# A change to a kernel

A Trainium2 kernel in raw Bass. Each change is traced through the code before it is run; then its result is given, and at the end why.

## The inputs

From the reference program:

~~~python
kernel_name = 'mk_flamingo_gated_d2_seqx_r4_80f387'
~~~

The reference program's inputs, by name, type and shape:

~~~text
x: float32 [8, 112, 512]
ctx_2048: float32 [8, 375, 512]
g_xattn: float32 [2]
g_ffn: float32 [2]
L0_xattn_decay: float32 []
L0_xattn_W_in: float32 [512, 512]
L0_xattn_b_in: float32 [512]
L0_xattn_W_out: float32 [512, 512]
L0_xattn_b_out: float32 [512]
L0_xattn_gamma: float32 [512]
L0_xattn_beta: float32 [512]
L0_ffn_router_w: float32 [32, 512]
L0_ffn_gate_w: float32 [32, 192, 512]
L0_ffn_up_w: float32 [32, 192, 512]
L0_ffn_down_w: float32 [32, 512, 192]
L1_xattn_W_fc: float32 [512, 512]
L1_xattn_b_fc: float32 [512]
L1_xattn_W_q: float32 [512, 512]
L1_xattn_b_q: float32 [512]
L1_xattn_W_k: float32 [512, 512]
L1_xattn_b_k: float32 [512]
L1_xattn_W_v: float32 [512, 512, 1, 1]
L1_xattn_b_v: float32 [512]
L1_ffn_w_router: float32 [2, 512]
L1_ffn_w_fc: float32 [2, 2048, 512]
L1_ffn_w_proj: float32 [2, 512, 2048]
~~~

## The kernel

This version passes the check below. Parts that the changes do not touch are left out, as marked.

~~~python
from contextlib import ExitStack
import numpy as np
import concourse.bass as bass
from concourse import mybir
F32 = mybir.dt.float32
BF16 = mybir.dt.bfloat16
I32 = mybir.dt.int32
U32 = mybir.dt.uint32
ACT = mybir.ActivationFunctionType
ALU = mybir.AluOpType
AX = mybir.AxisListType
B, S, T, D = 8, 112, 375, 512
N = B * S
P = 128
KD = D // P
E0, TOP, I0 = 32, 4, 192
# ... lines 17 to 22 stand in the diff
NB0 += NB0 % 2
NB1 = (N + E1 * (P - 1)) // P
IH = I0 // 2
CH = 512
# ... lines 27 to 33 stand in the diff
A_X = 0
A_K = A_X + B * D
A_V = A_K + B * KD * T
A_W = A_V + 3 * B * D
A_WFC, A_WQ, A_WK, A_WV = (A_W + i * KD * D for i in range(4))
A_SUP = A_WV + KD * D
A_C = A_SUP + KD * T
A_Z = A_C + 2 * KD * D
# ... lines 42 to 50 stand in the diff
A_XT1 = A_K + RW1
A_Y1 = A_XT1 + NB1 * D
A_L1 = A_Y1 + NB1 * D
def build(nc, x_in, ctx_in, wfc_in, wq_in, wk_in, wv_in, win_in, wout_in, cols_in, gamma_in, beta_in,
          bout_in, bv_in, rw0_in, rw1_in, gu_in, dn_in, ch_in, ident_in, sel_in, iota_in, tri_in, ones_in, out):
    h0_dram = nc.dram_tensor("h0_rows", [N, D], F32, kind="Internal").ap()
    y0_dram = nc.dram_tensor("y0_slots", [NB0 * P, D], F32, kind="Internal").ap()
# ... lines 58 to 60 left out
    with ExitStack() as ctx:
        def sb(name, shape, dt=F32):
            return ctx.enter_context(nc.sbuf_tensor(name, shape, dt))
        def sem(name):
            return ctx.enter_context(nc.semaphore(name))
        arena = sb("arena", [P, A_END])
        def at(off, words, parts=P):
            return arena[0:parts, off:off + words]
        x = at(A_X, B * D, S).rearrange("p (b d) -> p b d", b=B)
        ctxk = at(A_K, B * KD * T).rearrange("p (b k t) -> p b k t", b=B, k=KD)
        vals = at(A_V, 3 * B * D, TC).rearrange("p (c d) -> p c d", d=D)
        wfc, wq, wk, wv = (at(a, KD * D).rearrange("p (k d) -> p k d", k=KD) for a in (A_WFC, A_WQ, A_WK, A_WV))
        sup = at(A_SUP, KD * T).rearrange("p (k t) -> p k t", k=KD)
        w_in = at(A_C, KD * D).rearrange("p (k d) -> p k d", k=KD)
        w_out = at(A_C + KD * D, KD * D).rearrange("p (k d) -> p k d", k=KD)
        z = at(A_Z, B * D, S).rearrange("p (b d) -> p b d", b=B)
        hT = at(A_HT, KD * N).rearrange("p (k n) -> p k n", k=KD)
        gamma = at(A_FREE, D, S)
# ... lines 79 to 85 stand in the diff
        prod_rows = [at(A_HT + (3 + i) * T, T) for i in range(2)]
        summ = at(A_HT + 5 * T, D, B)
        lg0 = at(A_C + RW0, B * E0, S).rearrange("p (b e) -> p b e", b=B)
        lg1 = at(A_C + RW0, B * E1, S).rearrange("p (b e) -> p b e", b=B)
# ... lines 90 to 93 left out
        ident = sb("ident", [P, P])
        cols = sb("cols", [P, NCOL])
        gates = sb("gates", [P, 8])
        rw0 = sb("rw0", [P, KD * E0])
        rw1 = sb("rw1", [P, KD * E1])
        stats = sb("stats", [S, B, 6])
        mv = sb("mv", [S, B, 2])
        veps = sb("veps", [S, B])
        mhalf = sb("mhalf", [S, B])
        rstd = sb("rstd", [S, B])
        uT = sb("uT", [P, KD, B])
        s1T = sb("s1T", [P, KD, B])
        bC = sb("bC", [P, KD])
        lidx = sb("lidx", [P, NB0], U32)
        slot_u = sb("slot_u", [S, B * TOP], U32)
        wt = sb("wt", [S, B * TOP])
# ... lines 110 to 124 stand in the diff
        sems = {n: sem(n) for n in names}
        q = type("Sems", (), sems)
        block = ctx.enter_context(nc.Block())
        def dispatch_views(E, C, NB):
            pairs = B * C
            off = [A_Z]
            def take(words, parts=S):
                a = off[0]
                off[0] += words
                assert off[0] <= A_FREE
# ... lines 135 to 157 left out
            v["qm"] = take(pairs * NB // 2).bitcast(BF16).rearrange("p (c j) -> p c j", j=NB)
            v["q2"] = take(pairs * NB).bitcast(BF16).rearrange("p (c a j) -> p c a j", a=2, j=NB)
            v["cmp"] = v["rm"].rearrange("p c r -> p (c r)")[0:1, 0:NB * E].rearrange("p (j e) -> p j e", e=E)
            v["cmp_ok"] = NB * E <= pairs * P
            return v
        disp0 = dispatch_views(E0, TOP, NB0)
# ... lines 164 to 166 left out
            return [at(off + i * words, words, parts) for i in range(2)]
        xg = pair(A_Z, D)
        xT = [a.rearrange("p (k n) -> p k n", k=KD) for a in pair(A_Z + 2 * D, D)]
        sg = pair(A_Z + 4 * D, I0)
# ... lines 171 to 183 stand in the diff
        refT = at(A_REF, KD * N).rearrange("p (k n) -> p k n", k=KD)
        qT = at(A_QT, KD * N).rearrange("p (k n) -> p k n", k=KD)
        xT1 = at(A_XT1, NB1 * D).rearrange("p (j k n) -> p j k n", j=NB1, k=KD)
        y1 = at(A_Y1, NB1 * D).rearrange("p (j d) -> p j d", j=NB1)
# ... lines 188 to 191 left out
        g1 = [at(A_RING[0] - 8 * D + i * D, D, S) for i in range(8)]
        assert A_L1 + 6 * CH + 2 * D <= A_W
        gx0, gx1, gf0, gf1 = (gates[0:S, i:i + 1] for i in range(4))
        @block.sync
        def _(sp):
            def load(dst, src, s):
                sp.dma_start(dst, src).then_inc(s, 16)
# ... lines 199 to 206 stand in the diff
                load(ctxk[:, b], ctx_in[b].rearrange("p (k t) -> p k t", k=KD), q.ld_ctx)
            load(w_in, win_in.rearrange("p (k d) -> p k d", k=KD), q.ld_sum)
            load(w_out, wout_in.rearrange("p (k d) -> p k d", k=KD), q.ld_sum)
            load(gamma, gamma_in, q.ld_sum)
            load(beta, beta_in, q.ld_sum)
            load(bout, bout_in, q.ld_sum)
            load(sel, sel_in.rearrange("p (b s) -> p b s", b=B), q.ld_sum)
            load(ident[:], ident_in, q.ld_small)
            load(rw0[:], rw0_in, q.ld_small)
            load(rw1[:], rw1_in, q.ld_small)
            load(wq, wq_in.rearrange("p (k d) -> p k d", k=KD), q.ld_small)
            sp.wait_ge(q.sum_mm, 1)
            load(iota, iota_in[:, 0:P], q.ld_cst)
            load(tile_no, iota_in[0:S, P:P + B * TOP], q.ld_cst)
            load(tri, tri_in, q.ld_cst)
            load(ones_b, ones_in, q.ld_cst)
# ... lines 223 to 229 stand in the diff
                dst = at(A_RING[slot] + GU, 2 * D, IH)
# ... lines 231 to 252 stand in the diff
            def load_chunk(c, slot, s):
                for a in range(4):
                    w = RW1 // 4
                    sp.dma_start(at(A_CH[slot] + a * w, w), ch_in[c, :, a * w:(a + 1) * w]).then_inc(s, 16)
            sp.wait_ge(q.ref_ev, 16)
            sp.wait_ge(q.rt_mm, B)
            sp.wait_ge(q.x_based, 2 * B)
            def stage_qk(b, par):
                s = (q.qk0_landed, q.qk1_landed)[par]
                sp.dma_start(kb[par], ctxk[:, bass.ds(b, 1)].rearrange("p b k t -> p (b k) t")).then_inc(s, 16)
                sp.dma_start(qb[par], qT[:, :, bass.ds(b * S, S)]).then_inc(s, 16)
            stage_qk(0, 0)
            stage_qk(1, 1)
# ... lines 266 to 274 stand in the diff
                sp.dma_start(h1_dram[t * S:(t + 1) * S, :], z[:, t]).then_inc(q.h_stored1, 16)
            chunk_landed = (q.c0_landed, q.c1_landed)
            for c in range(NCH):
                sp.wait_ge(chunk_landed[c % 2], 64 * (c // 2 + 1))
                sp.sem_inc(q.ch_ready, 1)
                if c >= 1 and c + 1 < NCH:
                    sp.wait_ge(q.d1_mm, NB1 * c)
                    load_chunk(c + 1, (c + 1) % 2, chunk_landed[(c + 1) % 2])
            for j in range(NB1):
                sp.wait_ge(q.y1_ev, NB1 * (NCH - 1) + j + 1)
                sp.dma_start(y1_dram[j * P:(j + 1) * P, :], y1[:, j]).then_inc(q.y1_done, 16)
            for t in range(B):
                sp.wait_ge(q.out_ready, t + 1)
                sp.dma_start(out_rows[:, t], x[:, t]).then_inc(q.out_stored, 16)
            sp.wait_ge(q.out_stored, 16 * B)
        @block.gpsimd
        def _(pool):
# ... lines 292 to 298 left out
            for t in range(B):
                pool.tensor_tensor(x[:, t], x[:, t], beta, ALU.add).then_inc(q.x_based, 1)
            root(1)
            root(2)
            landed = (q.x0_landed, q.x1_landed)
            def token_column(j, par):
                pool.tensor_copy(idxb[:, par:par + 1], lidx[:, bass.ds(j, 1)]).then_inc(q.lidx_copied, 1)
            def gather(par, bufs, rows):
                pool.indirect_dma_start(out=bufs[par], out_offset=None, in_=rows,
                                        in_offset=bass.IndirectOffsetOnAxis(ap=idxb[:, par:par + 1], axis=0)
                                        ).then_inc(landed[par], 16)
            pool.wait_ge(q.list_ready, 1)
# ... lines 311 to 315 left out
            with pool.Fori(1, NB0 // 2) as i:
                for par in range(2):
# ... lines 318 to 320 left out
                    pool.sem_inc(q.idx_seen, 1)
                    gather(par, xg, h0_dram)
            gath = [q.gath0, q.gath1, q.gath2, q.gath3, q.gath4, q.gath5, q.gath6, q.gath7]
            pool.wait_ge(q.y0_stored, 16 * (NB0 // 2))
            pool.wait_ge(q.y1_stored, 16 * (NB0 // 2))
            for n in range(B * TOP):
                if n >= 8:
                    pool.wait_ge(q.comb_done, n - 7)
# ... lines 329 to 333 left out
            for t in range(B):
                pool.tensor_tensor(x[:, t], x[:, t], bv, ALU.add).then_inc(q.x_based, 1)
            root(4)
            pool.wait_ge(q.list_ready, 2)
            pool.wait_ge(q.h_stored1, 16 * B)
            for j in range(NB1):
# ... lines 340 to 343 left out
                pool.wait_ge(q.lidx_copied, NB0 + j + 1)
                gather(par, xg1, h1_dram)
            pool.wait_ge(q.y1_done, 16 * NB1)
            for t in range(B):
                pool.indirect_dma_start(out=g1[t], out_offset=None, in_=y1_dram,
                                        in_offset=bass.IndirectOffsetOnAxis(ap=slot_u[:, t:t + 1], axis=0)
# ... lines 350 to 356 stand in the diff
                bank = [0, 1, 2, 3, 4, 5, 0, 1, 2, 3, 4]
                for n in range(11):
                    act.wait_ge(q.kv_mm, b * 11 + (n + 1))
                    src = ps[:, bank[n], 0:T]
                    if n < KD:
                        ins = act.activation(sup[:, n], src, ACT.Relu, bias=cols[:, C_BFC + n:C_BFC + n + 1])
                    elif n < 2 * KD:
                        m = n - KD
                        if m == 0:
                            act.wait_ge(q.u_done, b * KD + KD)
                        ins = act.activation(ctxk[:, bass.ds(b, 1), m].rearrange("p b t -> p (b t)"), src,
                                             ACT.Identity, bias=cols[:, C_BK + m:C_BK + m + 1])
# ... lines 369 to 375 stand in the diff
            with act.Fori(2, 5) as b:
                kv(b)
# ... lines 378 to 385 stand in the diff
                act.activation(sg[par], ps[:, 2 + par, 0:I0], ACT.Silu).then_inc(q.silu_done, 1)
            def y_out(j, par, i):
                act.wait_ge(q.d_mm, j + 2)
                if i is not None:
                    act.wait_ge(stored[par], i * 16)
                act.activation(yb[par], ps[:, 6 + par, :], ACT.Copy).then_inc(q.y_ev, 1)
                act.wait_ge(q.y_ev, j + 1)
                act.dma_start(y0_dram[bass.ds(j * P, P), :], yb[par]).then_inc(stored[par], 16)
# ... lines 394 to 398 left out
            with act.Fori(2, NB0 // 2) as i:
                for par in range(2):
                    silu(i * 2 + par, par)
# ... lines 402 to 407 stand in the diff
                dst = (refT if n < 8 else qT)[:, m, half * 448:half * 448 + 448]
# ... lines 409 to 421 stand in the diff
            act.activation(wt[:, 0:B], disp1["m8"][:, :, 0:1].rearrange("p b k -> p (b k)"), ACT.Exp
                           ).then_inc(q.eexp_ready, 1)
            def l1(c, j):
                s = c * NB1 + j
                act.wait_ge(q.u1_mm, s + 1)
                act.activation(hf[j % 2], ps[:, j % 2, :], ACT.Copy, scale=0.5).then_inc(q.half_done, 1)
# ... lines 428 to 435 left out
            with act.Fori(1, NCH) as c:
# ... lines 437 to 441 left out
        def _(pe):
            def kv(b):
                bank = [0, 1, 2, 3, 4, 5, 0, 1, 2, 3, 4]
                last = [7, 8, 9, 10, 11, 6]
                first = isinstance(b, int) and b == 0
                for n in range(11):
                    if n >= 6:
                        pe.wait_ge(q.kv_ev, b * 11 + (n - 5))
                    elif not first:
                        pe.wait_ge(q.kv_ev, b * 11 + (last[n] - 11))
                    for k in range(KD):
                        if n < KD:
                            o = ps[:, bank[n], 0:T]
# ... lines 455 to 460 stand in the diff
                                m = n - KD
                                o, w, r = ps[:, bank[n], 0:T], wk[:, k, m * P:(m + 1) * P], sup[:, k]
                            else:
                                c = n - 2 * KD
                                o, w, r = ps[0:TC, bank[n], :], sup[:, k, c * TC:(c + 1) * TC], wv[:, k]
                        ins = pe.matmul(o, w, r, start=(k == 0), stop=(k == KD - 1))
                    ins.then_inc(q.kv_mm, 1)
            def summary():
                pe.wait_ge(q.ld_sum, 96)
                pe.wait_ge(q.u_done, KD * B)
# ... lines 471 to 502 left out
            def ranks(n, v, E):
# ... lines 504 to 506 left out
                for t in range(B - 1):
                    ins = pe.matmul(ps[0:S, 6, (t + 1) * E:B * E].rearrange("p (b e) -> p b e", e=E), ones_b[:, 0:S],
                                    mm[:, t:t + 1].to_broadcast([S, B - 1 - t, E]), start=False, stop=(t == B - 2))
# ... lines 510 to 512 left out
            def token_list(n, v, pairs, NB):
                pe.wait_ge(q.ready_r, n + 1)
                for c in range(pairs):
# ... lines 516 to 522 stand in the diff
            pe.wait_ge(q.ld_ctx, 16 * (B - 2))
            summary()
            with pe.Fori(2, 4) as b:
# ... lines 526 to 538 stand in the diff
                if not isinstance(j, int) or j >= 2:
                    pe.wait_ge(q.t_ev, j - 1)
                for k in range(KD):
                    ins = pe.transpose(ps[:, par, k * P:(k + 1) * P], xg[par][:, k * P:(k + 1) * P], ident[:])
                ins.then_inc(q.t_mm, 1)
            pe.sem_inc(q.d_mm, 1)
            def blk_up(j, par, off):
                pe.wait_ge(q.t_ev, j + 1)
                if not isinstance(j, int) or j >= 2:
                    pe.wait_ge(q.h_mul, j - 1)
                for k in range(KD):
                    ins = pe.matmul(ps[:, 2 + par, 0:2 * I0], xT[par][:, k], ring[:, bass.ds(off + k * 2 * I0, 2 * I0)],
                                    start=(k == 0), stop=(k == KD - 1))
                ins.then_inc(q.u_mm, 1)
            def blk_h(j, par):
                pe.wait_ge(q.h_mul, j + 1)
                if not isinstance(j, int) or j >= 2:
                    pe.wait_ge(q.h_ev, j - 1)
                for k in range(2):
                    ins = pe.transpose(ps[0:IH, 4 + par, k * P:(k + 1) * P], hm[par][:, k * IH:(k + 1) * IH], ident[:])
                ins.then_inc(q.h_mm, 1)
            def blk_d(j, par, off):
                pe.wait_ge(q.h_ev, j + 1)
                if not isinstance(j, int) or j >= 2:
                    pe.wait_ge(q.y_ev, j - 1)
                for k in range(2):
                    ins = pe.matmul(ps[:, 6 + par, :], hmT[par][:, k], ring[0:IH, bass.ds(off + GU + k * D, D)],
# ... lines 566 to 572 stand in the diff
                    off = place(j)
                    pe.wait_ge(q.w_ready, e + 1)
                    blk_up(j, par, off)
                if h:
                    blk_h(j - 1, 1 - par)
                if t:
                    blk_t(j + 1, 1 - par, i + par)
# ... lines 580 to 586 stand in the diff
            step(2, 0, 1)
            step(3, 1, 1)
            with pe.Fori(2, NB0 // 2 - 1) as i:
                for par in range(2):
                    step(i * 2 + par, par, i)
            i = NB0 // 2 - 1
            step(NB0 - 2, 0, i)
# ... lines 594 to 599 stand in the diff
                transposes(1, t)
            pe.wait_ge(q.tr_ev, 2 * B)
            for n in range(16):
# ... lines 603 to 612 left out
            for t in range(B):
                if t >= 2:
                    pe.wait_ge(q.rt_add, t - 1)
                for k in range(KD):
# ... lines 617 to 672 stand in the diff
            for j in range(NB1):
                pe.wait_ge(landed[j % 2], 16 * (NB0 // 2 + j // 2 + 1))
                if j >= 2:
                    pe.wait_ge(q.t1_ev, j - 1)
                if j == 0:
                    pe.wait_ge(q.list_ready, 2)
                for k in range(KD):
                    ins = pe.transpose(ps[:, 6 + j % 2, k * P:(k + 1) * P], xg1[j % 2][:, k * P:(k + 1) * P], ident[:])
                ins.then_inc(q.t1_mm, 1)
            pe.wait_ge(q.t1_ev, NB1)
            places = [pe.value_load(table[0:1, j:j + 1], min_val=0, max_val=E1 - 1) for j in range(NB1)]
# ... lines 684 to 727 left out
        def _(dve):
            count = [0]
            def chain(ins):
                count[0] += 1
                ins.then_inc(q.dve_done, 1)
                dve.wait_ge(q.dve_done, count[0])
            def layer_stats(rows):
# ... lines 735 to 740 left out
                dve.tensor_scalar(veps[:], mv[:, :, 1], EPS, None, ALU.add).then_inc(q.veps_ready, 1)
            def normalize(n, rows, s):
                dve.wait_ge(q.rstd_ready, n + 1)
# ... lines 744 to 750 stand in the diff
            chain(dve.tensor_tensor_scan(r_row, k_row, ones_row, 0.0, ALU.mult, ALU.add))
            chain(dve.tensor_reduce(gates[:, 5:6], r_row, AX.X, ALU.add))
            chain(dve.tensor_scalar(bC[:], cols[:, C_BIN:C_BIN + KD], gates[:, 5:6], None, ALU.mult))
            def decayed(b):
                for k in range(KD):
                    n = b * KD + k
                    if n >= 2:
                        dve.wait_ge(q.u_done, n - 1)
                    dve.tensor_tensor_reduce(prod_rows[n % 2], ctxk[:, b, k], r_row, 1.0, 0.0, ALU.mult, ALU.add,
                                             uT[:, k, b:b + 1]).then_inc(q.u_done, 1)
            decayed(0)
            dve.wait_ge(q.ld_ctx1, 16)
            decayed(1)
            dve.wait_ge(q.ld_ctx, 16 * (B - 2))
            for b in range(2, B):
                decayed(b)
            dve.wait_ge(q.ld_x, 16)
            layer_stats(x)
            normalize(0, x, q.z_ready)
            dve.wait_ge(q.ld_sum, 96)
            chain(dve.tensor_scalar(gamma, gamma, gx0, None, ALU.mult))
            dve.tensor_scalar(beta, beta, gx0, None, ALU.mult).then_inc(q.beta_ready, 1)
# ... lines 773 to 779 left out
            for t in range(B):
                dve.wait_ge(q.bc_mm, t + 1)
                dve.wait_ge(q.z_ready, t + 1)
                dve.tensor_tensor(z[:, t], z[:, t], ps[0:S, 6 + t % 2, :], ALU.add).then_inc(q.y_added, 1)
# ... lines 784 to 810 left out
            def sort(n, v, E, C, NB):
# ... lines 812 to 821 left out
                chain(dve.tensor_tensor(v["base"], v["cum"], v["nb"], ALU.subtract))
                chain(dve.tensor_scalar(v["base"], v["base"], float(P), None, ALU.mult))
                slot = v["slot"].rearrange("p (b e) -> p b e", b=B)
# ... lines 825 to 828 left out
                chain(dve.tensor_tensor(pick, oh.rearrange("p (b k) e -> p b k e", b=B),
                                        slot.rearrange("p b (o e) -> p b o e", o=1).to_broadcast([S, B, C, E]),
                                        ALU.mult))
                chain(dve.tensor_reduce(v["sk"], v["pick"].rearrange("p (c e) -> p c e", e=E), AX.X, ALU.add))
                dve.tensor_copy(slot_u[:, 0:pairs], v["sk"])
                chain(dve.tensor_copy(v["ski"], v["sk"]))
                dve.tensor_scalar(v["qi"], v["ski"], 7, None, ALU.logical_shift_right)
                chain(dve.tensor_scalar(v["ri"], v["ski"], P - 1, None, ALU.bitwise_and))
                dve.tensor_copy(v["qf"], v["qi"])
                chain(dve.tensor_copy(v["rf"], v["ri"]))
                cum0 = v["cum"][0:1].rearrange("p (o e) -> p o e", o=1).to_broadcast([1, NB, E])
                j0 = iota[0:1, 0:NB].rearrange("p (j o) -> p j o", o=1).to_broadcast([1, NB, E])
                chain(dve.tensor_tensor(v["cmp"], cum0, j0, ALU.is_le))
                chain(dve.tensor_reduce(v["eb"][0:1], v["cmp"], AX.X, ALU.add))
                chain(dve.tensor_scalar(v["eb"][0:1], v["eb"][0:1], float(E - 1), None, ALU.min))
# ... lines 844 to 852 stand in the diff
                        chain(dve.tensor_scalar(v["slot"][0:1, 0:NB], v["eb"][0:1], float(r), float(A_RING[r]),
                                                ALU.is_equal, ALU.mult))
                        chain(dve.tensor_tensor(t0, t0, v["slot"][0:1, 0:NB], ALU.add))
                    chain(dve.tensor_copy(table2[0:1, 0:NB], t0))
# ... lines 857 to 859 left out
                dve.tensor_tensor(v["rm"], io.to_broadcast([S, pairs, P]), rf.to_broadcast([S, pairs, P]), ALU.is_equal)
                chain(dve.tensor_tensor(v["qm"], io[:, :, 0:NB].to_broadcast([S, pairs, NB]),
                                        qf.to_broadcast([S, pairs, NB]), ALU.is_equal))
                tn = tile_no.rearrange("p (c o) -> p c o", o=1 if C == TOP else TOP)[:, :, 0:1]
                dve.tensor_tensor(v["q2"][:, :, 0], v["qm"], tn.to_broadcast([S, pairs, NB]), ALU.mult)
# ... lines 865 to 867 left out
                chain(dve.tensor_scalar(v["la"], ps[:, 6, 0:NB], float(S), None, ALU.mult))
                dve.tensor_tensor(lidx[:, 0:NB], v["la"], ps[:, 6, NB:2 * NB], ALU.add).then_inc(q.list_ready, 1)
# ... lines 870 to 883 left out
            dve.wait_ge(q.ld_cst, 64)
# ... lines 885 to 888 left out
            chain(dve.tensor_reduce(v["slot"].rearrange("p (b e) -> p b e", b=B),
                                    v["oh"].rearrange("p (b k e) -> p b e k", b=B, k=TOP), AX.X, ALU.add))
            dve.tensor_copy(v["m"], v["slot"]).then_inc(q.ready_m, 1)
# ... lines 892 to 902 left out
            def mul(j, par):
                dve.wait_ge(q.silu_done, j + 1)
                dve.tensor_tensor(hm[par], sg[par], ps[:, 2 + par, I0:2 * I0], ALU.mult).then_inc(q.h_mul, 1)
            def h_ev(j, par):
                dve.wait_ge(q.h_mm, j + 1)
                dve.tensor_copy(hmT[par].rearrange("p k n -> p (k n)"), ps[0:IH, 4 + par, 0:2 * P]).then_inc(q.h_ev, 1)
# ... lines 909 to 927 left out
            for k in range(B * TOP):
                t = k // TOP
                dve.wait_ge(gath[k % 8], 16 * (k // 8 + 1))
                if k % TOP:
                    dve.wait_ge(q.comb_done, k)
                dve.scalar_tensor_tensor(out=x[:, t], in0=g0[k % 8], scalar=wt[:, k:k + 1], in1=x[:, t],
                                         op0=ALU.mult, op1=ALU.add).then_inc(q.comb_done, 1)
            dve.wait_ge(q.comb_done, B * TOP)
            layer_stats(x)
            dve.wait_ge(q.rstd_ready, 4)
            for t in range(B):
                dve.tensor_scalar(z[:, t], x[:, t], mv[:, t, 0:1], rstd[:, t:t + 1], ALU.subtract, ALU.mult
                                  ).then_inc(q.h_ready, 1)
            dve.wait_ge(q.ld_bv, 16)
            dve.tensor_scalar(bv, bv, gx1, None, ALU.mult).then_inc(q.bv_ready, 1)
# ... lines 943 to 945 left out
            for t in range(B):
                dve.wait_ge(q.rt_mm, t + 1)
                dve.scalar_tensor_tensor(out=x[:, t], in0=ps[0:S, 4 + t % 2, :], scalar=gx1, in1=x[:, t],
# ... lines 949 to 995 stand in the diff
            logits(2, 1, E1, lg1)
            dve.wait_ge(q.h_stored1, 16 * B)
            diff = v["sk"].rearrange("p (b o) -> p b o", o=1)
# ... lines 999 to 1005 left out
            chain(dve.tensor_scalar(v["rf"], v["sk"], -1.0, None, ALU.mult))
# ... lines 1007 to 1020 left out
            def y_acc(s, j, first):
# ... lines 1022 to 1024 left out
                else:
                    dve.tensor_tensor(y1[:, j], y1[:, j], ps[:, 4 + j % 2, :], ALU.add).then_inc(q.y1_ev, 1)
# ... lines 1027 to 1039 left out
            for t in range(B):
                dve.wait_ge(gath[t], 16 * (B * TOP // 8 + 1))
                dve.scalar_tensor_tensor(out=x[:, t], in0=g1[t], scalar=wt[:, t:t + 1], in1=x[:, t],
                                         op0=ALU.mult, op1=ALU.add).then_inc(q.out_ready, 1)
def kernel(x, ctx_2048, g_xattn, g_ffn, L0_xattn_decay, L0_xattn_W_in, L0_xattn_b_in, L0_xattn_W_out,
# ... lines 1045 to 1055 left out
    f = {n: np.asarray(a) for n, a in dict(
        x=x, ctx=ctx_2048, win=L0_xattn_W_in, wout=L0_xattn_W_out, wfc=L1_xattn_W_fc, wq=L1_xattn_W_q,
        wk=L1_xattn_W_k, wv=np.asarray(L1_xattn_W_v).reshape(D, D), r0=L0_ffn_router_w, r1=L1_ffn_w_router,
        gate=L0_ffn_gate_w, up=L0_ffn_up_w, down=L0_ffn_down_w, fc=L1_ffn_w_fc, proj=L1_ffn_w_proj).items()}
    cols = np.zeros((P, NCOL), np.float32)
    for at, b in ((C_BIN, L0_xattn_b_in), (C_BFC, L1_xattn_b_fc), (C_BQ, L1_xattn_b_q), (C_BK, L1_xattn_b_k)):
# ... lines 1062 to 1077 left out
    arrays = dict(
# ... lines 1079 to 1083 left out
        bv=across(L1_xattn_b_v, S), rw0=split_rows(f["r0"].T), rw1=split_rows(f["r1"].T), gu=gu, dn=dn, ch=ch,
        ident=np.eye(P, dtype=np.float32), sel=sel.reshape(B, B * S), iota=iota,
# ... lines 1086 to 1094 left out
~~~

## The check

Each version is built for the chip and then run in the instruction-level simulator with its race detector on. The run must end, and the outputs must be finite and agree with the reference within bounds. A version can fail by a data race, a semaphore race, a deadlock, NaN or inf, wrong values, a read of memory that it has not written, or a refusal by the build. The simulator fills memory that was never written with NaN and refuses most reads of bytes that still belong to an earlier tile.

## Change 1, to the kernel above

~~~diff
--- before.py
+++ after.py
@@ -17,6 +17,7 @@
 E1, HID = 2, 2048
 H, DG = 16, 32
 TC = T // 3
+UB = H // 2
 EPS = 1e-5
 SCALE = 1.0 / float(np.sqrt(DG))
 NB0 = (N * TOP + E0 * (P - 1)) // P
@@ -27,7 +28,7 @@
 NCH = HID // CH
 GU = KD * 2 * I0
 RW0 = GU + 2 * D
-NR0 = 4
+NR0 = 3
 RW1 = E1 * 2 * KD * CH
 C_BIN, C_BFC, C_BQ, C_BK, C_GX, C_GF, C_DEC, C_PID = 0, 4, 8, 12, 16, 18, 20, 21
 NCOL = 24
@@ -42,9 +43,10 @@
 A_HT = A_Z + B * D
 A_FREE = A_HT + KD * N
 A_END = A_FREE + RW0
-A_RING = [A_FREE, A_C, A_WK, A_WK + RW0]
+A_RING = [A_FREE, A_C, A_Z + 4 * D + 4 * I0 + 4 * P + 2 * D]
 A_CST = A_C + 3600
-A_G0 = A_WK
+A_G0 = [a + i * D for a in (A_FREE, A_C) for i in range(4)]
+A_BV = A_FREE + 4 * D
 A_REF = A_WK
 A_QT = A_C
 A_CH = [A_W, A_K]
@@ -79,7 +81,7 @@
         beta = at(A_FREE + D, D, S)
         bout = at(A_FREE + 2 * D, D, B)
         sel = at(A_FREE + 3 * D, B * S, B).rearrange("p (b s) -> p b s", b=B)
-        bv = at(A_FREE, D, S)
+        bv = at(A_BV, D, S)
         ones_row = at(A_HT, T)
         k_row = at(A_HT + T, T)
         r_row = at(A_HT + 2 * T, T)
@@ -110,15 +112,15 @@
         table = sb("table", [1, 96], I32)
         table2 = sb("table2", [1, 64], I32)
         idxb = sb("idxb", [P, 2], U32)
-        nmx = sb("nmx", [S, 2, 4])
-        psum_e = sb("psum_e", [S, 2, 4])
-        rinv = sb("rinv", [S, 2, 4])
+        nmx = sb("nmx", [S, 2, 2])
+        psum_e = sb("psum_e", [S, 2, 2])
+        rinv = sb("rinv", [S, 2, 2])
         ps = ctx.enter_context(nc.psum_tensor("ps", [P, 8, 512], F32))
-        names = """ld_kv ld_ctx1 ld_ctx ld_x ld_sum ld_cst ld_small ld_bv gates_ready u_done kv_mm kv_ev
+        names = """ld_kv ld_wk ld_wv ld_ctx1 ld_ctx ld_x ld_sum ld_cst ld_small ld_bv gates_ready u_done kv_mm kv_ev
             ch_ready s1_mm s1_ready sum_mm sum_ready bc_mm y_added beta_ready bv_ready z_ready x_based veps_ready rstd_ready h_ready h_stored0
             h_stored1 tr_mm tr_ev lg_mm lg_ev ediff_ready eexp_ready ready_m rank_mm ready_r list_mm list_ready dve_done
             pool_done w_ready x0_landed x1_landed t_mm t_ev u_mm silu_done h_mul h_mm h_ev d_mm y_ev y0_stored y1_stored
-            w0_landed w1_landed w2_landed w3_landed gath0 gath1 gath2 gath3 gath4 gath5 gath6 gath7 comb_done
+            w0_landed w1_landed w2_landed gath0 gath1 gath2 gath3 gath4 gath5 gath6 gath7 comb_done
             ref_mm ref_ev rt_mm rt_add qk0_landed qk1_landed s_mm mx_ready e_done pt_mm pt_ev pv_mm o_done
             c0_landed c1_landed t1_mm t1_ev u1_mm half_done l_done h1_mm h1_ev d1_mm y1_ev y1_done out_ready out_stored
             lidx_copied idx_seen""".split()
@@ -171,13 +173,12 @@
         hm = pair(A_Z + 4 * D + 2 * I0, I0)
         hmT = [a.rearrange("p (k n) -> p k n", k=2) for a in pair(A_Z + 4 * D + 4 * I0, 2 * P, IH)]
         yb = pair(A_Z + 4 * D + 4 * I0 + 4 * P, D)
-        g0 = [at(A_G0 + i * D, D, S) for i in range(8)]
+        g0 = [at(a, D, S) for a in A_G0]
         ring = arena[:, :]
         A_AT = A_Z
-        prob = [at(A_AT + i * 4 * T, 4 * T, S).rearrange("p (h t) -> p h t", h=4) for i in range(2)]
-        pT = at(A_AT + 8 * T, 12 * S, TC).rearrange("p (c h s) -> p c h s", c=3, h=4)
-        o_t = at(A_AT + 8 * T + 12 * S, 2 * P, S).rearrange("p (a n) -> p a n", a=2)
-        A_KB = A_AT + 8 * T + 12 * S + 2 * P
+        prob = [at(A_AT + i * 2 * T, 2 * T, S).rearrange("p (h t) -> p h t", h=2) for i in range(2)]
+        pT = at(A_AT + 4 * T, 6 * S, TC).rearrange("p (i s) -> p i s", i=6)
+        A_KB = A_AT + 4 * T + 6 * S
         kb = [at(A_KB + i * KD * T, KD * T).rearrange("p (k t) -> p k t", k=KD) for i in range(2)]
         qb = [at(A_KB + 2 * KD * T + i * KD * S, KD * S).rearrange("p (k s) -> p k s", k=KD) for i in range(2)]
         assert A_KB + 2 * KD * T + 2 * KD * S <= A_END
@@ -199,8 +200,8 @@
             load(cols[:], cols_in, q.ld_kv)
             load(wfc, wfc_in.rearrange("p (k d) -> p k d", k=KD), q.ld_kv)
             load(ctxk[:, 0], ctx_in[0].rearrange("p (k t) -> p k t", k=KD), q.ld_kv)
-            load(wk, wk_in.rearrange("p (k d) -> p k d", k=KD), q.ld_kv)
-            load(wv, wv_in.rearrange("p (k d) -> p k d", k=KD), q.ld_kv)
+            load(wk, wk_in.rearrange("p (k d) -> p k d", k=KD), q.ld_wk)
+            load(wv, wv_in.rearrange("p (k d) -> p k d", k=KD), q.ld_wv)
             load(x, x_in.rearrange("p (b d) -> p b d", b=B), q.ld_x)
             load(ctxk[:, 1], ctx_in[1].rearrange("p (k t) -> p k t", k=KD), q.ld_ctx1)
             for b in range(2, B):
@@ -223,7 +224,7 @@
             for t in range(B):
                 sp.wait_ge(q.h_ready, t + 1)
                 sp.dma_start(h0_dram[t * S:(t + 1) * S, :], z[:, t]).then_inc(q.h_stored0, 16)
-            landed = [q.w0_landed, q.w1_landed, q.w2_landed, q.w3_landed]
+            landed = [q.w0_landed, q.w1_landed, q.w2_landed]
             def load_expert(e, slot):
                 dst = at(A_RING[slot], GU)
                 sp.dma_start(dst, gu_in[bass.ds(e, 1)].rearrange("e p n -> (e p) n")).then_inc(landed[slot], 16)
@@ -231,22 +232,24 @@
                 sp.dma_start(dst, dn_in[bass.ds(e, 1)].rearrange("e p n -> (e p) n")).then_inc(landed[slot], 16)
             load_expert(0, 0)
             load_expert(1, 1)
-            sp.wait_ge(q.kv_mm, 11 * B)
+            sp.wait_ge(q.list_ready, 1)
             load_expert(2, 2)
-            load_expert(3, 3)
-            sp.wait_ge(q.list_ready, 1)
             for e in range(NR0 - 1):
                 sp.wait_ge(landed[e], 32)
                 sp.sem_inc(q.w_ready, 1)
-            with sp.Fori(0, E0 // NR0 - 1) as i:
+            def next_expert(e, slot, rounds):
+                ahead = (slot + NR0 - 1) % NR0
+                sp.wait_ge(landed[ahead], rounds)
+                sp.sem_inc(q.w_ready, 1)
+                done = sp.value_load(table[0:1, bass.ds(e + 64, 1)], min_val=2, max_val=NB0 + 1)
+                sp.wait_ge(q.d_mm, done)
+                load_expert(e + NR0, slot)
+            with sp.Fori(0, (E0 - NR0) // NR0) as i:
                 for slot in range(NR0):
-                    ahead = (slot + NR0 - 1) % NR0
-                    sp.wait_ge(landed[ahead], i * 32 + (32 if slot == 0 else 64))
-                    sp.sem_inc(q.w_ready, 1)
-                    done = sp.value_load(table[0:1, bass.ds(i * NR0 + (64 + slot), 1)], min_val=2, max_val=NB0 + 1)
-                    sp.wait_ge(q.d_mm, done)
-                    load_expert(i * NR0 + (NR0 + slot), slot)
-            sp.wait_ge(landed[NR0 - 1], 32 * (E0 // NR0))
+                    next_expert(i * NR0 + slot, slot, i * 32 + (32 if slot == 0 else 64))
+            for e in range((E0 - NR0) // NR0 * NR0, E0 - NR0):
+                next_expert(e, e % NR0, 32 * ((e + NR0 - 1) // NR0 + 1))
+            sp.wait_ge(landed[(E0 - 1) % NR0], 32 * ((E0 - 1) // NR0 + 1))
             sp.sem_inc(q.w_ready, 1)
             sp.wait_ge(q.d_mm, NB0 + 1)
             load(bv, bv_in, q.ld_bv)
@@ -266,9 +269,9 @@
             load_chunk(0, 0, q.c0_landed)
             with sp.Fori(1, B // 2) as i:
                 for par in range(2):
-                    sp.wait_ge(q.s_mm, i * 8 + (4 * par - 4))
+                    sp.wait_ge(q.s_mm, i * (2 * UB) + (par - 1) * UB)
                     stage_qk(i * 2 + par, par)
-            sp.wait_ge(q.o_done, 4 * B)
+            sp.wait_ge(q.o_done, UB * B + 2)
             load_chunk(1, 1, q.c1_landed)
             for t in range(B):
                 sp.wait_ge(q.h_ready, 2 * B + t + 1)
@@ -350,7 +353,7 @@
                                         ).then_inc(gath[t], 16)
         @block.scalar
         def _(act):
-            act.wait_ge(q.ld_kv, 80)
+            act.wait_ge(q.ld_kv, 48)
             act.activation(gates[:, 4:5], cols[:, C_DEC:C_DEC + 1], ACT.Sigmoid).then_inc(q.gates_ready, 1)
             act.activation(gates[:, 0:4], cols[:, C_GX:C_GX + 4], ACT.Tanh).then_inc(q.gates_ready, 1)
             def kv(b):
@@ -369,7 +372,7 @@
                     else:
                         c = n - 2 * KD
                         ins = act.activation(vals[:, bass.ds(b * 3 + c, 1)].rearrange("p b t -> p (b t)"),
-                                             ps[0:TC, bank[n], :], ACT.Copy)
+                                             ps[0:TC, bank[n], :], ACT.Copy, scale=gates[0:TC, 1:2])
                     ins.then_inc(q.kv_ev, 1)
             for b in range(2):
                 kv(b)
@@ -378,8 +381,7 @@
             act.wait_ge(q.ediff_ready, 1)
             d = disp0["m8"][:, :, 0:TOP]
             act.activation(wt[:].rearrange("p (b k) -> p b k", b=B), d, ACT.Exp).then_inc(q.eexp_ready, 1)
-            with act.Fori(5, B) as b:
-                kv(b)
+            kv(5)
             stored = (q.y0_stored, q.y1_stored)
             def silu(j, par):
                 act.wait_ge(q.u_mm, j + 1)
@@ -402,6 +404,8 @@
                     y_out(i * 2 + (par - 2), par, i - 1)
             for par in range(2):
                 y_out(NB0 - 2 + par, par, NB0 // 2 - 1)
+            with act.Fori(6, B) as b:
+                kv(b)
             for n in range(16):
                 act.wait_ge(q.ref_mm, n + 1)
                 m, half = (n % 8) // 2, n % 2
@@ -409,13 +413,13 @@
                 bias = cols[:, (C_BFC if n < 8 else C_BQ) + m:(C_BFC if n < 8 else C_BQ) + m + 1]
                 act.activation(dst, ps[:, n % 4, 0:448], ACT.Relu if n < 8 else ACT.Identity,
                                bias=bias).then_inc(q.ref_ev, 1)
-            def exps(s, par):
-                act.wait_ge(q.mx_ready, s + 1)
-                for h in range(4):
-                    ins = act.activation(prob[par][:, h], ps[0:S, h, 0:T], ACT.Exp, bias=nmx[:, par, h:h + 1],
-                                         scale=SCALE, accum_out=psum_e[:, par, h:h + 1])
+            def exps(u, par):
+                act.wait_ge(q.mx_ready, u + 1)
+                for h in range(2):
+                    ins = act.activation(prob[par][:, h], ps[0:S, 2 * par + h, 0:T], ACT.Exp,
+                                         bias=nmx[:, par, h:h + 1], scale=SCALE, accum_out=psum_e[:, par, h:h + 1])
                 ins.then_inc(q.e_done, 1)
-            with act.Fori(0, 2 * B) as i:
+            with act.Fori(0, UB * B // 2) as i:
                 for par in range(2):
                     exps(i * 2 + par, par)
             act.wait_ge(q.ediff_ready, 2)
@@ -455,6 +459,8 @@
                             w = wfc[:, k, n * P:(n + 1) * P]
                             r = ctxk[:, bass.ds(b, 1), k].rearrange("p b t -> p (b t)")
                         else:
+                            if first and k == 0 and n in (KD, 2 * KD):
+                                pe.wait_ge(q.ld_wk if n == KD else q.ld_wv, 16)
                             if n == KD:
                                 pe.wait_ge(q.kv_ev, b * 11 + (k + 1))
                             if n < 2 * KD:
@@ -516,7 +522,7 @@
                     ins = pe.matmul(ps[:, 6, 0:2 * NB], v["rm"][:, c], v["q2"][:, c].rearrange("p a j -> p (a j)"),
                                     start=(c == 0), stop=(c == pairs - 1))
                 ins.then_inc(q.list_mm, 1)
-            pe.wait_ge(q.ld_kv, 80)
+            pe.wait_ge(q.ld_kv, 48)
             kv(0)
             pe.wait_ge(q.ld_ctx1, 16)
             kv(1)
@@ -526,13 +532,11 @@
                 kv(b)
             pe.wait_ge(q.ld_small, 64)
             routed(0, 0, rw0, E0)
-            with pe.Fori(4, 6) as b:
-                kv(b)
+            kv(4)
             pe.wait_ge(q.ld_cst, 64)
             ranks(0, disp0, E0)
-            kv(6)
+            kv(5)
             token_list(0, disp0, B * TOP, NB0)
-            kv(7)
             landed = (q.x0_landed, q.x1_landed)
             def blk_t(j, par, i):
                 pe.wait_ge(landed[par], i * 16 + 16)
@@ -566,7 +570,7 @@
                                     start=(k == 0), stop=(k == 1))
                 ins.then_inc(q.d_mm, 1)
             def place(j):
-                return pe.value_load(table2[0:1, bass.ds(j, 1)], min_val=A_WK, max_val=A_FREE)
+                return pe.value_load(table2[0:1, bass.ds(j, 1)], min_val=min(A_RING), max_val=max(A_RING))
             def step(j, par, i, up=True, h=True, t=True, d=True):
                 if up:
                     e = pe.value_load(table[0:1, bass.ds(j, 1)], min_val=0, max_val=E0 - 1)
@@ -580,7 +584,7 @@
                 if d:
                     blk_d(j - 2, par, place(j - 2))
             pe.wait_ge(q.list_ready, 1)
-            pe.wait_ge(q.kv_ev, 11 * B)
+            pe.wait_ge(q.kv_ev, 11 * 6)
             blk_t(0, 0, 0)
             step(0, 0, 0, h=False, d=False)
             step(1, 1, 0, d=False)
@@ -594,6 +598,12 @@
             step(NB0 - 1, 1, i, t=False)
             step(NB0, 0, i, up=False, t=False)
             step(NB0 + 1, 1, i, up=False, h=False, t=False)
+            pe.wait_ge(q.silu_done, NB0)
+            pe.wait_ge(q.h_mul, NB0)
+            pe.wait_ge(q.h_ev, NB0)
+            with pe.Fori(6, B) as b:
+                kv(b)
+            pe.wait_ge(q.kv_ev, 11 * B)
             for t in range(B):
                 if t >= 2:
                     pe.wait_ge(q.tr_ev, B + t - 1)
@@ -617,56 +627,55 @@
                     ins = pe.transpose(ps[0:S, 4 + t % 2, k * P:(k + 1) * P], refT[:, k, t * S:(t + 1) * S], ident[:])
                 ins.then_inc(q.rt_mm, 1)
             landed_qk = (q.qk0_landed, q.qk1_landed)
-            def scores(s, b2, par, g):
-                if g == 0:
+            def scores(u, b2, par, n):
+                if n == 0:
                     pe.wait_ge(landed_qk[par], b2 * 32 + 32)
-                if not isinstance(s, int) or s >= 1:
-                    pe.wait_ge(q.e_done, s)
-                for h in range(4):
-                    lo = h * DG
-                    ins = pe.matmul(ps[0:S, h, 0:T], qb[par][lo:lo + DG, g], kb[par][lo:lo + DG, g],
+                if not isinstance(u, int) or u >= 2:
+                    pe.wait_ge(q.e_done, u - 1)
+                for h in range(2):
+                    g, lo = n // 2, (2 * (n % 2) + h) * DG
+                    ins = pe.matmul(ps[0:S, 2 * (n % 2) + h, 0:T], qb[par][lo:lo + DG, g], kb[par][lo:lo + DG, g],
                                     start=True, stop=True)
                 ins.then_inc(q.s_mm, 1)
-            def att(s, b, g):
-                pe.wait_ge(q.e_done, s + 1)
-                if not isinstance(s, int) or s >= 1:
-                    pe.wait_ge(q.pt_ev, s)
-                for c in range(3):
-                    for h in range(4):
-                        ins = pe.transpose(ps[0:TC, 4 + c, h * S:(h + 1) * S],
-                                           prob[g % 2][:, h, c * TC:(c + 1) * TC], ident[0:S, 0:S])
+            def turn_probs(u, n):
+                pe.wait_ge(q.e_done, u + 1)
+                if not isinstance(u, int) or u >= 1:
+                    pe.wait_ge(q.pt_ev, u)
+                for i in range(6):
+                    c, h = i // 2, i % 2
+                    ins = pe.transpose(ps[0:TC, 4 + i // 3, (i % 3) * S:(i % 3 + 1) * S],
+                                       prob[n % 2][:, h, c * TC:(c + 1) * TC], ident[0:S, 0:S])
                 ins.then_inc(q.pt_mm, 1)
-                pe.wait_ge(q.pt_ev, s + 1)
-                if not isinstance(s, int) or s >= 1:
-                    pe.wait_ge(q.o_done, s)
-                for h in range(4):
+            def weigh(u, b, n):
+                pe.wait_ge(q.pt_ev, u + 1)
+                pe.wait_ge(q.o_done, u + 1)
+                for h in range(2):
                     for c in range(3):
-                        v = vals[:, bass.ds(b * 3 + c, 1), (4 * g + h) * DG:(4 * g + h + 1) * DG]
-                        ins = pe.matmul(ps[0:S, 7, h * DG:(h + 1) * DG], pT[:, c, h], v.rearrange("p b d -> p (b d)"),
-                                        start=(c == 0), stop=(c == 2))
+                        v = vals[:, bass.ds(b * 3 + c, 1), (2 * n + h) * DG:(2 * n + h + 1) * DG]
+                        ins = pe.matmul(ps[0:S, 6 + n % 2, h * DG:(h + 1) * DG], pT[:, 2 * c + h],
+                                        v.rearrange("p b d -> p (b d)"), start=(c == 0), stop=(c == 2))
                 ins.then_inc(q.pv_mm, 1)
+            def att_pair(i, last=False):
+                for par in range(2):
+                    for n in range(UB):
+                        u = i * (2 * UB) + (par * UB + n)
+                        over = last and par == 1
+                        if n + 2 < UB:
+                            scores(u + 2, i, par, n + 2)
+                        elif not over:
+                            scores(u + 2, i + par, 1 - par, n + 2 - UB)
+                        weigh(u, i * 2 + par, n)
+                        if not (over and n == UB - 1):
+                            turn_probs(u + 1, (n + 1) % UB)
             pe.wait_ge(q.rt_add, B)
+            pe.sem_inc(q.o_done, 2)
             scores(0, 0, 0, 0)
-            for g in range(3):
-                scores(g + 1, 0, 0, g + 1)
-                att(g, 0, g)
-            scores(4, 0, 1, 0)
-            att(3, 0, 3)
-            def att_batch(b, b2, par, last=False):
-                for g in range(4):
-                    s = b * 4 + g
-                    if g < 3:
-                        scores(s + 1, b2, par, g + 1)
-                    elif not last:
-                        scores(s + 1, b2 + par, 1 - par, 0)
-                    att(s, b, g)
-            att_batch(1, 0, 1)
-            with pe.Fori(1, B // 2 - 1) as i:
-                for par in range(2):
-                    att_batch(i * 2 + par, i, par)
-            att_batch(B - 2, B // 2 - 1, 0)
-            att_batch(B - 1, B // 2 - 1, 1, last=True)
-            pe.wait_ge(q.o_done, 4 * B)
+            scores(1, 0, 0, 1)
+            turn_probs(0, 0)
+            with pe.Fori(0, B // 2 - 1) as i:
+                att_pair(i)
+            att_pair(B // 2 - 1, last=True)
+            pe.wait_ge(q.o_done, UB * B + 2)
             routed(2, 1, rw1, E1)
             ranks(1, disp1, E1)
             token_list(1, disp1, B, NB1)
@@ -744,7 +753,7 @@
                 for t in range(B):
                     dve.tensor_scalar(z[:, t], rows[:, t], mv[:, t, 0:1], rstd[:, t:t + 1], ALU.subtract, ALU.mult
                                       ).then_inc(s, 1)
-            dve.wait_ge(q.ld_kv, 80)
+            dve.wait_ge(q.ld_kv, 48)
             chain(dve.memset(ones_row, 1.0))
             dve.wait_ge(q.gates_ready, 2)
             chain(dve.tensor_scalar(k_row, ones_row, gates[:, 4:5], None, ALU.mult))
@@ -844,9 +853,12 @@
                 dve.tensor_copy(table[0:1, 0:NB], v["eb"][0:1])
                 if n == 0:
                     chain(dve.tensor_scalar(table[0:1, 64:64 + E], v["cum"][0:1], 1.0, None, ALU.add))
-                    chain(dve.tensor_scalar(v["la"][0:1].bitcast(I32), table[0:1, 0:NB], NR0 - 1, None,
-                                            ALU.bitwise_and))
-                    chain(dve.tensor_copy(v["eb"][0:1], v["la"][0:1].bitcast(I32)))
+                    t0i = v["la"][0:1].bitcast(I32)
+                    chain(dve.tensor_scalar(t0i, v["eb"][0:1], 11.0, None, ALU.mult))
+                    chain(dve.tensor_scalar(t0i, t0i, 5, None, ALU.logical_shift_right))
+                    chain(dve.tensor_copy(v["slot"][0:1, 0:NB], t0i))
+                    chain(dve.scalar_tensor_tensor(out=v["eb"][0:1], in0=v["slot"][0:1, 0:NB], scalar=float(-NR0),
+                                                   in1=v["eb"][0:1], op0=ALU.mult, op1=ALU.add))
                     t0 = v["la"][0:1]
                     chain(dve.tensor_scalar(t0, v["eb"][0:1], 0.0, float(A_RING[0]), ALU.is_equal, ALU.mult))
                     for r in range(1, NR0):
@@ -949,47 +961,48 @@
                                          op0=ALU.mult, op1=ALU.add).then_inc(q.rt_add, 1)
             dve.wait_ge(q.rt_add, B)
             base = count[0]
-            PER = 5
-            def row_max(s, par):
-                dve.wait_ge(q.s_mm, s + 1)
-                dve.tensor_reduce(nmx[:, par], ps[0:S, 0:4, 0:T], AX.X, ALU.max).then_inc(q.dve_done, 1)
-            def scaled_max(s, par, n):
-                dve.wait_ge(q.dve_done, n)
+            def row_max(u, par, n):
+                dve.wait_ge(q.s_mm, u + 1)
+                dve.tensor_reduce(nmx[:, par], ps[0:S, 2 * par:2 * par + 2, 0:T], AX.X, ALU.max
+                                  ).then_inc(q.dve_done, 1)
+                dve.wait_ge(q.dve_done, n + 1)
                 dve.tensor_scalar(nmx[:, par], nmx[:, par], -SCALE, None, ALU.mult).then_inc(q.mx_ready, 1)
-            def p_ev(s):
-                dve.wait_ge(q.pt_mm, s + 1)
-                dve.tensor_copy(pT.rearrange("p c h s -> p c (h s)"), ps[0:TC, 4:7, 0:4 * S]).then_inc(q.pt_ev, 1)
-            def out_add(s, b, g, par, n):
+            def probs_out(u):
+                dve.wait_ge(q.pt_mm, u + 1)
+                dve.tensor_copy(pT.rearrange("p (a i) s -> p a (i s)", a=2), ps[0:TC, 4:6, 0:3 * S]
+                                ).then_inc(q.pt_ev, 1)
+            def out_add(u, b, m, n):
+                par = m % 2
                 dve.reciprocal(rinv[:, par], psum_e[:, par]).then_inc(q.dve_done, 1)
                 dve.wait_ge(q.dve_done, n + 1)
-                dve.tensor_scalar(rinv[:, par], rinv[:, par], gx1, None, ALU.mult).then_inc(q.dve_done, 1)
-                dve.wait_ge(q.dve_done, n + 2)
-                dve.wait_ge(q.pv_mm, s + 1)
-                dve.tensor_tensor(o_t[:, par].rearrange("p (h d) -> p h d", h=4),
-                                  ps[0:S, 7, 0:P].rearrange("p (h d) -> p h d", h=4),
-                                  rinv[:, par].rearrange("p (h o) -> p h o", o=1).to_broadcast([S, 4, DG]), ALU.mult
-                                  ).then_inc(q.dve_done, 1)
-                dve.wait_ge(q.dve_done, n + 3)
-                xs = x[:, bass.ds(b, 1), g * P:(g + 1) * P].rearrange("p b d -> p (b d)")
-                dve.tensor_tensor(xs, xs, o_t[:, par], ALU.add).then_inc(q.o_done, 1)
-            PER = 4
+                dve.wait_ge(q.pv_mm, u + 1)
+                for h in range(2):
+                    lo = (2 * m + h) * DG
+                    xs = x[:, bass.ds(b, 1), lo:lo + DG].rearrange("p b d -> p (b d)")
+                    ins = dve.scalar_tensor_tensor(out=xs, in0=ps[0:S, 6 + par, h * DG:(h + 1) * DG],
+                                                   scalar=rinv[:, par, h:h + 1], in1=xs, op0=ALU.mult, op1=ALU.add)
+                ins.then_inc(q.o_done, 1)
+            PER = 2
             def att_batch(b, last=False):
-                for g in range(4):
-                    s = b * 4 + g
-                    n = s * PER + (base + 1)
-                    if not (last and g == 3):
-                        row_max(s + 1, (g + 1) % 2)
-                        scaled_max(s + 1, (g + 1) % 2, n + 1)
-                        n = n + 1
-                    p_ev(s)
-                    out_add(s, b, g, g % 2, n)
-            row_max(0, 0)
-            scaled_max(0, 0, base + 1)
+                for m in range(UB):
+                    u = b * UB + m
+                    n = u * PER + (base + 2)
+                    ahead = not (last and m >= UB - 2)
+                    if ahead:
+                        row_max(u + 2, m % 2, n)
+                    elif m == UB - 1:
+                        n = n - 1
+                    out_add(u, b, m, n + 1 if ahead else n)
+                    if not (last and m == UB - 1):
+                        probs_out(u + 1)
+            row_max(0, 0, base)
+            row_max(1, 1, base + 1)
+            probs_out(0)
             with dve.Fori(0, B - 1) as b:
                 att_batch(b)
             att_batch(B - 1, last=True)
-            count[0] = base + PER * 4 * B
-            dve.wait_ge(q.o_done, 4 * B)
+            count[0] = base + PER * UB * B
+            dve.wait_ge(q.o_done, UB * B + 2)
             layer_stats(x)
             normalize(4, x, q.h_ready)
             v = disp1
~~~

### Trace

1. The hunks in order.
- `UB = 8`; `NR0` 4→3; `A_RING[2]` moves into the Z/HT area; `A_G0` and `A_BV` move.
- `prob`, `pT` and `kb` shrink to two heads per unit; `nmx`, `psum_e` and `rinv` become [S,2,2]; `o_t` goes.
- `ld_kv` splits into `ld_kv`, `ld_wk` and `ld_wv`; `w3_landed` goes.
- The sync ring becomes `next_expert` with a tail; `stage_qk` and `o_done` thresholds change.
- Scalar: value copies scaled by `gates[0:TC, 1:2]`; kv(6), kv(7) move behind the experts; `exps` per unit on banks 2*par+h.
- Tensor: kv order and waits; attention as scores two ahead, `weigh`, `turn_probs`; a preset `o_done` of 2.
- Vector: division by three for slots; attention loop with `row_max(u + 2)`, `out_add(u)`, `probs_out(u + 1)`.

2. Loads. cols, wfc and ctxk[:,0] give 3*16 = 48, matching the three waits. For wk and wv, the first batch waits at n=4 and n=8, k=0, for 16 each. These are the first reads, so the split holds.

3. Ring memory. GU=1536 and RW0=2560. With A_Z as 0: xg and xT end at 2048, sg and hm at 2816, hmT at 3328, yb at 4352. Slot 2 spans 4352..6912, below A_FREE at 7680. It overlays dispatch scratch and hT, and its first load follows `sp.wait_ge(q.list_ready, 1)`. Logits, ranks and the list precede that increment. The allocation of scratch and lines 870-883 are left out, so later use of scratch is not visible.

4. Ring counts. First, w_ready is 2. e=0 waits landed[2]>=32 and loads 3 into slot 0; e=1 waits landed[0]>=64. The loop has 29//3 = 9 trips, e=0..26. Tail e=27 waits landed[2]>=320 (expert 29, tenth in its slot). e=28 waits landed[0]>=352 (expert 30, eleventh). The last wait is landed[1]>=352 for expert 31. w_ready totals 2+29+1 = 32, exact.

5. Can three slots starve the pipe? NB0 is 59, then 60. Before up of block j, downs through j-3 are issued. With one block or more per expert, e-3 ends at or before j-3, so its slot frees. An expert without a block between could put a block of e-3 at j-2 and stall. The average load is 3584/32 = 112 rows, but the lines that count the blocks are left out; a conditional risk only.

6. Slot numbers: `eb*11 >> 5` gives 0 for 2 (22), 1 for 3 (33), 8 for 26 (286), 9 for 27 (297), 9 for 29 (319), 10 for 30 and 31. These equal floor(e/3). `slot*(-3)+eb` then yields 0..2. Each result is chained before it is read, and integer conversion precedes the shift.

7. `g0` lies at A_FREE..+2048 and A_C..+2048, while bv takes A_FREE+2048..+2560. Gathers wait for all y stores, which follow all downs; bv waits `d_mm` NB0+1. qT at A_C is written only after the second round of `h_ready`, itself after all combines. No overlap remains.

8. Is the gate ready when scalar reads it for value copies? Vector waits `gates_ready` 2 before `u_done`, and scalar waits `u_done` 4 at n=4, before n=8. Ordered. The Trainium skill's ScalarE page allows a per-partition scale. Multiplying values by gx1 replaces multiplying rinv by it, so the arithmetic agrees.

9. kv(6), kv(7) reuse banks 0..5. `t_ev` was waited by `blk_up`, then silu_done, h_mul and h_ev reach NB0. Before the experts, kv_ev is 66, and kv(6) n=0 asks 62. Scalar runs kv(5), experts, kv(6), kv(7) in the same order as tensor. This part closes.

10. Staging: i=1 par=0 waits s_mm 8, par=1 waits 16, so the old q/k are consumed. Banks: scores(u+2) waits e_done u+1, so exps(u) has left them. turn_probs(u+1) waits pt_ev u+1. weigh(u) waits o_done u+1, which with the preset 2 means out_add(u-2) has finished on bank 6+u%2. The preset precedes every vector increment, since those need pv_mm, so it is no semaphore ambiguity.

11. Vector counts. row_max(0) and row_max(1) reach base+2. u=0: max base+3, reciprocal waits base+4. u=62: n=base+126, wait 127. u=63: n=base+127, wait 128. The total 2*64 agrees.

12. Now the two-deep statistics. nmx: row_max(u+2) waits s_mm u+3, and scores(u+2) waited e_done u+1, so exps(u) has read it. prob: turn_probs(u) is ahead of scores(u+2) on tensor; matmuls complete in order, so exps(u+2) follows the transposes.

13. psum_e at u=0. Who reads it, and may exps(2) write before that? exps(0) writes `psum_e[:, 0, ...]`. Vector issues `row_max(u + 2, m % 2, n)`, whose final tensor_scalar raises mx_ready to 3. Only afterwards comes `dve.reciprocal(rinv[:, par], psum_e[:, par])` for u=0, par=0. Scalar's exps(2) waits just `act.wait_ge(q.mx_ready, u + 1)`, i.e. 3, and writes `accum_out=psum_e[:, 0, h:h+1]`, the same bytes. Its preceding exps(1) needs only mx_ready 2.

14. Could another edge hold exps(2) behind reciprocal(0)? scores(2) needs e_done 1, nothing from out_add(0). The first wait needing out_add(0) is weigh(2)'s o_done 3, which does not feed exps(2). So the read and the overwrite are unordered. At u=30 it is the same: mx_ready 33 releases exps(32), with reciprocal(30) issued afterwards. The last pair is u=61 against exps(63); u=62 and 63 have no successor. The removed form worked one ahead, so its successor used the other half.

15. A short reciprocal probably beats a long exponential's accumulator write, so values may survive, but no semaphore guarantees it. The engines are independent, as the Trainium skill's architecture page says. The race occurs on every schedule as a missing order. Forecast: the race detector reports psum_e, scalar write against vector read.

Verdict before the run: it fails with a data race (chance of passing: 12 in 100).

### Result

The version failed with a data race.

~~~text
RaceCondition: Single-core race (core 0)
WRITE(psum_e) without proper synchronization with prior op READ(psum_e) which is DVE instruction #506, but this WRITE is only synchronized with DVE instructions through #505.
Prior Instruction I-5879 : DVE Reciprocal out=[dt.float32@rinv_set:[[4, 112], [1, 2]]] in=[dt.float32@psum_e_set:[[4, 112], [1, 2]]]  update:S[dve_done]++1
Current Instruction I-1075 : ACT Activation wait:S[mx_ready]>=R[Activation_tmp_1072] out=[dt.float32@arena_set+42172:[[52412, 112], [1, 375]], dt.float32@psum_e_set:[[4, 112], [1, 1]]] in=[dt.float32@ps_set:[[4096, 112], [1, 375]], dt.float32@nmx_set:[[4, 112], [1, 1]], 0.17677669529663687, 0] func=ActivationFunctionType.Exp 
~~~

## Trying a fix

Step 13 found this: the write in I-1075, an ACT Activation waiting on `mx_ready`, is synchronized through DVE #505, while the `psum_e` read is the Reciprocal, #506. The reciprocal must precede `row_max(u + 2)`, whose `mx_ready` increment then covers it; the counts move accordingly.

~~~diff
--- before.py
+++ after.py
@@ -972,8 +972,9 @@
                 dve.tensor_copy(pT.rearrange("p (a i) s -> p a (i s)", a=2), ps[0:TC, 4:6, 0:3 * S]
                                 ).then_inc(q.pt_ev, 1)
-            def out_add(u, b, m, n):
-                par = m % 2
+            def invert_sums(par, n):
                 dve.reciprocal(rinv[:, par], psum_e[:, par]).then_inc(q.dve_done, 1)
                 dve.wait_ge(q.dve_done, n + 1)
+            def out_add(u, b, m):
+                par = m % 2
                 dve.wait_ge(q.pv_mm, u + 1)
                 for h in range(2):
@@ -989,9 +990,10 @@
                     n = u * PER + (base + 2)
                     ahead = not (last and m >= UB - 2)
+                    if not ahead and m == UB - 1:
+                        n = n - 1
+                    invert_sums(m % 2, n)
                     if ahead:
-                        row_max(u + 2, m % 2, n)
-                    elif m == UB - 1:
-                        n = n - 1
-                    out_add(u, b, m, n + 1 if ahead else n)
+                        row_max(u + 2, m % 2, n + 1)
+                    out_add(u, b, m)
                     if not (last and m == UB - 1):
                         probs_out(u + 1)
~~~

`probs_out(u)` already orders `exps(u)` before the earlier reciprocal, and the wait for n + 1 finishes it before `mx_ready` can release `exps(u + 2)`. `row_max` then waits n + 2. The last two reciprocals wait base + 127 and base + 128, so the total stays 128. No cyclic wait appears. The remaining risk is a later fault, in the second dispatch or in left-out lines, that the early stop hid. Chance of passing: 86 in 100.

The patched version passed the check.

The patched version passed with the race gone; it was not run on a chip. The patch cures the fault and keeps the two-ahead scores. It gives up the overlap of `exps(u + 2)` with `reciprocal(u)`. "The reciprocal must precede `row_max(u + 2)`" is too strong: preceding that function's last `tensor_scalar`, which raises `mx_ready`, is enough, and further `psum_e` places could also separate the accesses.

## Why change 1 failed

The deciding rule comes from the code and the message: a semaphore orders only what precedes its increment. Before the change, `out_add(s)` came before `row_max(s + 2)`, so its reciprocal preceded the next release of the same half.

On a chip the engines run independently (the Trainium skill's architecture page) and nothing orders the pair. The reciprocal has no wait before it, while the exponential runs through 375 elements before its sum is complete, so the values would likely survive. Harm is possible but not shown; not run.

The trace in hindsight. The forecast was right. Step 13 decided it by pairing the write with the read, and step 14's conclusion that no other edge orders them holds. Step 14 is wrong on one point: the first wait that needs `out_add(0)` is not `weigh(2)`'s for `o_done` 3. `probs_out(1)` follows `out_add(0)` on vector and raises `pt_ev` to 2, for which `weigh(1)` already waits. Tensor issues `weigh(1)` after `scores(2)`, so this wait does not hold back `exps(2)` either.

Step 1 is wrong on one point: `kb` does not shrink. Each `kb` buffer keeps its `KD * T` words, and only its base `A_KB` moves; the buffers that shrink are `prob` and `pT`. The verdict does not rest on it.

Step 3 left scratch use open because of unseen lines, and step 7's order for `qT` leans on partly unseen transposes. Step 5's stall depended on an expert without a block. The patched version keeps the three-slot ring and the same placement, and it ends without deadlock or race, so those doubts are settled for the check's inputs only. Whether other routing could stall the ring is not run.

To carry over. When a producer is moved from one unit ahead to two, recount every buffer indexed by parity, accumulator outputs included. For each, check that the last read comes before an increment for which the next write to that place waits, directly or through other waits.
